# A change to a kernel

A Trainium2 kernel in raw Bass. Each change is traced through the code before it is run; then its result is given, and at the end why.

## The inputs

From the reference program:

~~~python
kernel_name = 'mk_conv_attn_hybrid_d2_conv_nhwc128_r4_824e5c'
~~~

The reference program's inputs, by name, type and shape:

~~~text
x: float32 [16, 16, 16, 32]
L0_conv_w_qkv: float32 [32, 384]
L0_conv_w_out: float32 [128, 32]
L0_conv_b_out: float32 [32]
L0_conv_g_ln: float32 [32]
L0_conv_b_ln: float32 [32]
L1_attn_Wq: float32 [32, 32]
L1_attn_Wk: float32 [32, 32]
L1_attn_Wv: float32 [32, 32]
L1_ffn_W: float32 [32, 32]
L1_ffn_V: float32 [32, 32]
L1_ffn_gamma: float32 [32]
L1_ffn_beta: float32 [32]
~~~

## The kernel

This version passes the check below. Parts that the changes do not touch are left out, as marked.

~~~python
from contextlib import ExitStack
import numpy as np
import concourse.bass as bass
from concourse import mybir
ALU = mybir.AluOpType
ACT = mybir.ActivationFunctionType
F32 = mybir.dt.float32
BF16 = mybir.dt.bfloat16
I32 = mybir.dt.int32
AX_X = mybir.AxisListType.X
P = 128
def conv_attn_rnn(nc, x, w_qkv, w_out, b_out, g_ln, b_ln, w_q, w_k, w_v, w_ffn, v_ffn, gamma, beta, out):
    B, HH, WW, C = x.shape
    T = HH * WW
    G = P // C
    R = B // G
    HALVES = T // P
    HEADS = w_out.shape[0] // C
    TW = HALVES * P
    RC = G * HALVES * C
    ATTN_SCALE = float(C) ** -0.5
    MASKED = -1e30
    EPS = 1e-5
    assert (P, G, R, HALVES, HEADS) == (128, 4, 4, 2, 4)
    STRIDE = 8
    CHUNKS = T // STRIDE
    WARM = 12
    LEAD = -(-WARM // STRIDE)
    STEPS = WARM + STRIDE
    AGREE = 2.0 ** -20
    with ExitStack() as ctx:
        def sb(name, shape, dt=F32):
            return ctx.enter_context(nc.sbuf_tensor(name, shape, dt))
        def sem(name):
            return ctx.enter_context(nc.semaphore(name))
        bank = [ctx.enter_context(nc.psum_tensor(f"bank{i}", [P, 512], F32)) for i in range(8)]
# ... lines 37 to 49 left out
        w_raw = sb("w_raw", [C, 3 * P + 5 * C + 2])
        small4 = sb("small4", [P, 5 * C + 2])
        gam4 = small4[:, 5 * C:5 * C + 1]
        bet4 = small4[:, 5 * C + 1:5 * C + 2]
        small_bd = sb("small_bd", [P, 5, G, C])
        wvT_bd = sb("wvT_bd", [P, P])
# ... lines 56 to 61 left out
        rep_id = sb("rep_id", [C, G, C])
        negid_b = sb("negid_b", [P, P], BF16)
        blockmask = sb("blockmask", [P, HEADS, C])
        groupavg = sb("groupavg", [P, G, C])
# ... lines 66 to 79 left out
        xb = sb("xb", [P, R, G * HALVES, C])
        qmax_b = sb("qmax_b", [P, R, HALVES, G, HEADS], BF16)
        kmax_b = sb("kmax_b", [P, R, G], BF16)
        qshift = sb("qshift", [P, R, P], BF16)
        kshift = sb("kshift", [P, R, P], BF16)
        eqk = sb("eqk", [P, R, G, 512])
        gram = sb("gram", [C + 1, R, G * P])
# ... lines 87 to 129 left out
        s_wsmall = sem("s_wsmall")
        s_rep = sem("s_rep")
        s_wqkv4 = sem("s_wqkv4")
        s_small4 = sem("s_small4")
        s_wout = sem("s_wout")
        s_lnp = sem("s_lnp")
# ... lines 136 to 145 left out
        s_xnk = sem("s_xnk")
        s_xn1 = sem("s_xn1")
        s_xb = sem("s_xb")
        s_wqkb = sem("s_wqkb")
        s_wprep = sem("s_wprep")
        s_wpe = sem("s_wpe")
        s_wev = sem("s_wev")
        s_maxA = sem("s_maxA")
        s_redA = sem("s_redA")
        s_negA = sem("s_negA")
        s_shA = sem("s_shA")
        s_qk = sem("s_qk")
        s_expA = sem("s_expA")
# ... lines 159 to 203 left out
        s_worst = sem("s_worst")
        s_votes = sem("s_votes")
        s_flag = sem("s_flag")
        s_mm = sem("s_mm")
        s_state = sem("s_state")
        s_kept = sem("s_kept")
        def batches(dram, r, h):
            rows = dram.rearrange("(g r) (h q) w c -> r h (q w) g c", g=G, h=HALVES)
            return rows[r, h]
        def place(s):
            at = (s - WARM) // STRIDE
            return (s - WARM) % STRIDE, at, max(0, -at)
        def step_by_step(engine):
            engine.wait_ge(s_flag, 1)
            return engine.If(engine.value_load(again[0:1, 0:1], min_val=0, max_val=P) > 0)
        xbank = [bank[4], bank[5], bank[6], bank[5]]
        assert R == 4
        block = ctx.enter_context(nc.Block())
        @block.sync
        def _(sp):
            def load(r):
                for h in range(HALVES):
                    sp.dma_start(x_tok[:, r, h], batches(x, r, h)).then_inc(s_x[r], 16)
            load(0)
            sp.dma_start(w_raw[:, 0:3 * P], w_qkv).then_inc(s_wraw, 16)
            load(1)
            load(2)
            sp.dma_start(wout_sb[:], w_out).then_inc(s_wout, 16)
            sp.dma_start(brow[C:C + 1, :], b_out.rearrange("(a c) -> a c", a=1)).then_inc(s_wout, 16)
            load(3)
            sp.dma_start(gln_bc[:], g_ln.partition_broadcast(P)).then_inc(s_lnp, 16)
            sp.dma_start(bln_bc[:], b_ln.partition_broadcast(P)).then_inc(s_lnp, 16)
            for n, w in enumerate((w_q, w_k, w_v, w_ffn, v_ffn)):
                sp.dma_start(w_raw[:, 3 * P + n * C:3 * P + (n + 1) * C], w).then_inc(s_wsmall, 16)
            for n, w in enumerate((gamma, beta)):
                at = 3 * P + 5 * C + n
                sp.dma_start(w_raw[:, at:at + 1], w.rearrange("(c a) -> c a", a=1)).then_inc(s_wsmall, 16)
            def store(time):
                for r in range(R):
                    sp.wait_ge(s_fin, time * R + r + 1)
                    for h in range(HALVES):
                        sp.dma_start(batches(out, r, h), out_tok[:, r, h]).then_inc(s_stored, 16)
            store(0)
            with step_by_step(sp):
                store(1)
                sp.wait_ge(s_stored, 2 * 16 * R * HALVES)
            sp.wait_ge(s_stored, 16 * R * HALVES)
        @block.gpsimd
        def _(pool):
            count = [0]
            def link(ins):
                count[0] += 1
                ins.then_inc(s_pool, 1)
                pool.wait_ge(s_pool, count[0])
            def select(t, op, fill, base, pattern, mult=1):
                return pool.affine_select(out=t, in_=t, compare_op=op, fill=fill, base=base,
                                          pattern=pattern, channel_multiplier=mult)
            link(pool.memset(ident[:], 0.0))
            select(ident[:], ALU.not_equal, 1.0, 0, [[-1, P]]).then_inc(s_ident, 1)
            link(pool.memset(rep_id[:], 0.0))
            select(rep_id[:], ALU.not_equal, 1.0, 0, [[0, G], [-1, C]]).then_inc(s_ident, 1)
            link(pool.memset(halfneg[:], -0.5))
            link(pool.memset(sel32[:], 0.0))
            def gn(r):
                pool.wait_ge(s_gnve, r + 1)
                pool.tensor_tensor(gn_rs[:, r:r + 1], gn_ve[:, r:r + 1], halfneg[:, 0:1], ALU.pow).then_inc(s_gnrs, 1)
            def gn_cast(r):
                pool.wait_ge(s_xnT, r + 1)
                pool.tensor_copy(xnT_b[:, r], xnT[:, r]).then_inc(s_xnTb, 1)
            gn(0)
            link(select(sel32[:], ALU.not_equal, 1.0, 0, [[-HEADS, 8], [-1, HEADS], [0, C]]))
            gn(1)
            link(pool.memset(sel4[:], 0.0))
            select(sel4[:], ALU.not_equal, 1.0, 0, [[-1, G], [0, P]]).then_inc(s_const, 1)
            gn(2)
            gn_cast(1)
            link(pool.memset(blockmask[:], 1.0))
            link(select(blockmask[:], ALU.is_ge, 0.0, 0, [[-C, HEADS], [0, C]]))
            select(blockmask[:], ALU.is_ge, 0.0, C - 1, [[C, HEADS], [0, C]], -1).then_inc(s_const, 1)
            gn(3)
            gn_cast(2)
            gn_cast(3)
            pool.wait_ge(s_lnp, 32)
            for r in range(R):
                pool.wait_ge(s_x[r], 16 * HALVES)
                pool.tensor_tensor(xb[:, r], x_tok[:, r].rearrange("p h g c -> p (h g) c"),
                                   bln_bc[:, None, :].broadcast_to([P, 8, C]), ALU.add).then_inc(s_xb, 1)
            link(pool.memset(sel8[:], 0.0))
            link(select(sel8[:], ALU.not_equal, 1.0, 0, [[-1, 8], [0, P]]))
# ... lines 293 to 295 left out
            link(select(mask_st[:], ALU.is_ge, MASKED, 0, [[1, P]], -1))
            link(pool.memset(groupavg[:], 0.0))
            for g in range(G - 1):
                link(select(groupavg[:], ALU.not_equal, 1.0 / G, -C * g, [[0, G], [-1, C]]))
            select(groupavg[:], ALU.not_equal, 1.0 / G, -C * (G - 1), [[0, G], [-1, C]]).then_inc(s_const, 1)
            def heads(r):
                pool.wait_ge(s_z4, G * (r + 1))
                link(pool.tensor_tensor(z4[:, r, :, 0:2 * C], z4[:, r, :, 0:2 * C], z4[:, r, :, 2 * C:4 * C], ALU.add))
                pool.tensor_tensor(z[:, r], z4[:, r, :, 0:C], z4[:, r, :, C:2 * C], ALU.add).then_inc(s_z, 1)
                pool.wait_ge(s_z, r + 1)
                pool.tensor_tensor(zg[:, r], z[:, r], gln_bc[:, None, :].broadcast_to([P, 8, C]),
                                   ALU.mult).then_inc(s_zg, 1)
            def power(n, r):
                pool.wait_ge(s_ve[n], r + 1)
                pool.tensor_tensor(ln_rs[:, n, r], ln_ve[:, n, r], halfneg[:], ALU.pow).then_inc(s_rs[n], 1)
            heads(0)
            power(0, 0)
            heads(1)
            power(1, 0)
            power(0, 1)
            heads(2)
            power(1, 1)
            power(0, 2)
            heads(3)
            power(1, 2)
            power(0, 3)
            power(1, 3)
            for r in range(R):
                power(2, r)
            pool.wait_ge(s_bnve, 1)
            pool.tensor_tensor(bn_sc[:, 1:2], bn_sc[:, 0:1], halfneg[:, 0:1], ALU.pow).then_inc(s_bnrs, 1)
            pool.memset(state[:, :, 0:STRIDE - 1], 0.0).then_inc(s_kept, 1)
            with step_by_step(pool):
                with pool.Fori(0, CHUNKS) as j:
                    pool.wait_ge(s_state, (j + 1) * STRIDE + 1)
                    pool.tensor_copy(ys[:, :, bass.ds(j, 1), :], state[:, :, None, :]).then_inc(s_kept, 1)
        @block.scalar
        def _(act):
            def evac(dst, src, ready, n, done):
                act.wait_ge(ready, n)
                act.copy(dst, src).then_inc(done, 1)
            evac(wqkv4[:], bank[0][:, 0:3 * P], s_rep, 1, s_wqkv4)
            for r in range(R):
                evac(xn1[:, r, :, :, 0:C], xbank[r][:, 0:256].rearrange("p (h g c) -> p h g c", h=2, g=G),
                     s_xnk, r + 1, s_xn1)
            evac(small4[:], bank[7][:, 0:5 * C + 2], s_rep, 2, s_small4)
            def exp_a(r):
                for g in range(G):
                    act.wait_ge(s_qk, r * G + g + 1)
                    act.activation(eqk[:, r, g], bank[g][:], ACT.Exp).then_inc(s_expA, 1)
            def square(n, src, r):
                act.wait_ge(s_sqin[n], r + 1)
                act.activation(sq[:, n, r], src[:, r], ACT.Square).then_inc(s_sq[n], 1)
            def square_z(r):
                act.wait_ge(s_z, r + 1)
                act.activation(sq[:, 0, r], z[:, r], ACT.Square).then_inc(s_sq[0], 1)
            def gram_out(r):
                evac(gram[:, r], bank[4][0:C + 1, :], s_gram, r + 1, s_gramS)
            def project(r):
                evac(tnT[:, r], bank[5][:, 0:TW], s_T, r + 1, s_tnT)
                evac(tnT_b[:, r], bank[5][:, 0:TW], s_T, r + 1, s_tnTb)
                evac(uT[:, r], bank[6][:, 0:TW], s_u, r + 1, s_uT)
                evac(uT_b[:, r], bank[6][:, 0:TW], s_u, r + 1, s_uTb)
                evac(v1[:, r, :, :, 0:C], bank[6][:, 256:512].rearrange("p (h g c) -> p h g c", h=2, g=G),
                     s_u, r + 1, s_v1)
            def values_out(r):
                evac(pvT[:, r], bank[7][:].rearrange("p (b t) -> p b t", b=2), s_pv, 2 * (r + 1), s_pvT)
            def exp_b(r):
                for g in range(G):
                    act.wait_ge(s_st, r * G + g + 1)
                    act.activation(probsT[:, r, g], bank[g][:, 0:3 * P], ACT.Exp).then_inc(s_expB, 1)
            def finish(r):
                evac(tn2T[:, r], bank[4][:, 0:TW], s_T2, r + 1, s_tn2T)
                evac(wxT[:, r], bank[4][:, 0:TW], s_wx, r + 1, s_wxS)
            def square_1(r):
                square(1, tc[:, 0], r)
            def square_2(r):
                square(2, tc[:, 1], r)
            exp_a(0)
            gram_out(0)
            for r in range(1, R):
                if r >= 2:
                    square_z(r - 2)
                exp_a(r)
                if r < R - 1:
                    gram_out(r)
                if r >= 2:
                    square_1(r - 2)
            project(0)
            gram_out(3)
            square_z(2)
            project(1)
            exp_b(0)
            square_z(3)
            square_1(2)
            project(2)
            square_1(3)
            exp_b(1)
            values_out(0)
            project(3)
            square_2(0)
            exp_b(2)
            values_out(1)
            finish(0)
            square_2(1)
            exp_b(3)
            values_out(2)
            finish(1)
            square_2(2)
            values_out(3)
            finish(2)
            square_2(3)
            act.activation(table_in[:], halfneg[:, 0:1], ACT.Sigmoid)
            finish(3)
            for s in range(STEPS):
                m, at, j0 = place(s)
                dst = warm[:, s, :, j0:] if s < WARM else ys[:, :, :, s - WARM]
                if s == 0:
                    act.wait_ge(s_rows, 2)
                    act.wait_ge(s_wxn, 1)
                    src = wxn[:, m, :, 0:CHUNKS - j0]
                else:
                    act.wait_ge(s_pre, s)
                    src = bank[s % 2][:, 0:R * CHUNKS].rearrange("p (r j) -> p r j", r=R)[:, :, j0:]
# ... lines 420 to 427 left out
        def _(dve):
            count = [0]
            def link(ins):
                count[0] += 1
                ins.then_inc(s_dve, 1)
                dve.wait_ge(s_dve, count[0])
            dve.memset(qshift[:], 0.0)
            dve.memset(kshift[:], 0.0)
            dve.memset(sshift[:], 0.0)
            dve.memset(ones_f[:], 1.0)
# ... lines 438 to 441 left out
            dve.tensor_copy(ident_b[:], ident[:])
            link(dve.tensor_scalar(negid_b[:], ident[:], -1.0, None, ALU.mult))
            def gn_stats_of(r):
                dve.wait_ge(s_xT, r + 1)
                link(dve.bn_stats(gn_stats[:, r], xbank[r][:, 0:TW]))
                link(dve.bn_aggr(gn_mv[:, r], gn_stats[:, r]))
                dve.tensor_scalar(gn_ve[:, r:r + 1], gn_mv[:, r, 1:2], EPS, None, ALU.add).then_inc(s_gnve, 1)
            def gn_apply(r):
                dve.wait_ge(s_gnrs, r + 1)
                dve.tensor_scalar(xnT[:, r], xbank[r][:, 0:TW], gn_mv[:, r, 0:1], gn_rs[:, r:r + 1],
                                  ALU.subtract, ALU.mult).then_inc(s_xnT, 1)
            def weights_1():
                dve.wait_ge(s_const, 2)
                dve.wait_ge(s_wout, 32)
                for b in range(G):
                    dve.tensor_copy(ctxo[:, b, :, P:P + HEADS],
                                    blockmask[:, :, 0:1].rearrange("p h o -> p o h").broadcast_to([P, G, HEADS]))
                link(dve.tensor_reduce(wout_sum[:], wout_sb[:], AX_X, ALU.add))
                link(dve.tensor_scalar(wout_sum[:], wout_sum[:], 1.0 / C, None, ALU.mult))
                link(dve.tensor_scalar(wout_c[:], wout_sb[:], wout_sum[:, 0:1], ATTN_SCALE, ALU.subtract, ALU.mult))
                dve.tensor_tensor(wout_bd[:], wout_c[:, None, :].broadcast_to([P, HEADS, C]), blockmask[:],
                                  ALU.mult).then_inc(s_wprep, 1)
                link(dve.tensor_reduce(bsum[C:C + 1, :], brow[C:C + 1, :], AX_X, ALU.add))
                link(dve.tensor_scalar(bsum[C:C + 1, :], bsum[C:C + 1, :], 1.0 / C, None, ALU.mult))
                dve.tensor_scalar(proj[C:C + 1, 0:C], brow[C:C + 1, :], bsum[C:C + 1, 0:1], None, ALU.subtract)
                dve.memset(proj[C:C + 1, P:P + 1], 1.0)
            def weights_2():
                dve.wait_ge(s_wpe, 1)
                dve.tensor_copy(wv_t[:], bank[7][:, 0:C]).then_inc(s_wev, 1)
            def weights_3():
                dve.wait_ge(s_wpe, 2)
                dve.tensor_copy(proj[0:C, 0:P], bank[7][0:C, 0:P]).then_inc(s_wev, 1)
            def weights_4():
                dve.wait_ge(s_small4, 1)
                dve.tensor_tensor(small_bd[:], small4[:, 0:5 * C].rearrange("p (n c) -> p n c", n=5)[:, :, None, :]
                                  .broadcast_to([P, 5, G, C]), blockmask[:, None].broadcast_to([P, 5, G, C]),
                                  ALU.mult).then_inc(s_wprep, 1)
            def weights_5():
                dve.wait_ge(s_wpe, 3)
                dve.tensor_scalar(score_bd[:], bank[7][:, 0:P], ATTN_SCALE, None, ALU.mult)
                dve.tensor_copy(wvT_bd[:], bank[7][:, P:2 * P])
                dve.tensor_copy(wT_bd[:], bank[7][:, 2 * P:3 * P])
                dve.tensor_copy(vT_bd[:], bank[7][:, 3 * P:4 * P]).then_inc(s_wev, 1)
                dve.memset(v1[:, :, :, :, C + 1:], 0.0)
                dve.memset(v1[:, :, :, :, C:C + 1], 1.0)
                dve.memset(warm[:, :, :, 0:LEAD], 0.0).then_inc(s_rows, 1)
            def max_a(r):
                for g in range(G):
                    dve.wait_ge(s_maxA, r * G + g + 1)
                    dve.tensor_reduce(qmax_b[:, r, :, g, :],
                                      bank[g][:, 0:256].rearrange("p (h e d) -> p h e d", h=2, d=C), AX_X, ALU.max)
                    dve.tensor_reduce(kmax_b[:, r, g:g + 1], bank[g][:, 256:512], AX_X, ALU.max).then_inc(s_redA, 1)
            def shift_a(r):
                dve.wait_ge(s_negA, r + 1)
                dve.tensor_copy(qshift[0:32, r], bank[5][0:32, 384:])
                dve.tensor_copy(kshift[0:G, r], bank[6][0:G, 384:]).then_inc(s_shA, 1)
            def contexts(r):
                m = [bank[5 + half][:, 0:272].rearrange("p (g n) -> p g n", g=2) for half in range(2)]
                for half in range(2):
                    dve.wait_ge(s_ctx, 2 * r + half + 1)
                    ins = dve.reciprocal(ksum_r[:, r, 2 * half:2 * half + 2], m[half][:, :, P])
                link(ins)
                for g in range(G):
                    ins = dve.scalar_tensor_tensor(
                        out=ctxo[:, r, g, 0:P], in0=m[g // 2][:, g % 2, 0:P], scalar=ksum_r[:, r, g:g + 1],
                        in1=blockmask[:].rearrange("p h c -> p (h c)"), op0=ALU.mult, op1=ALU.mult)
                    if g % 2:
                        ins.then_inc(s_ctxS, 1)
            def heads(r, gs):
                for g in gs:
                    dve.wait_ge(s_out, r * G + g + 1)
                    o = bank[(7, 4)[g % 2]][:, 0:264].rearrange("p (h n) -> p h n", h=2)
                    rq = qsum_r[:, r, g].rearrange("p (h e) -> p h e", h=2)
                    link(dve.reciprocal(rq, o[:, :, P:P + HEADS]))
                    dve.tensor_tensor(z4[:, r].rearrange("p (h g) (e c) -> p g h e c", h=2, e=HEADS)[:, g],
                                      o[:, :, 0:P].rearrange("p h (e c) -> p h e c", e=HEADS),
                                      rq[:, :, :, None].broadcast_to([P, 2, HEADS, C]), ALU.mult).then_inc(s_z4, 1)
            def bc(t):
                return t[:, :, None].broadcast_to([P, G * HALVES, C])
            def variance(n, r):
                dve.wait_ge(s_sq[n], r + 1)
                link(dve.tensor_reduce(ln_sum[:, n, r], sq[:, n, r], AX_X, ALU.add))
                dve.tensor_scalar(ln_ve[:, n, r], ln_sum[:, n, r], 1.0 / C, EPS, ALU.mult, ALU.add).then_inc(s_ve[n], 1)
            def center(n, src, r):
                link(dve.tensor_reduce(ln_mean[:, n, r], src[:, r], AX_X, ALU.add))
                link(dve.tensor_scalar(ln_mean[:, n, r], ln_mean[:, n, r], 1.0 / C, None, ALU.mult))
                dve.tensor_tensor(tc[:, n - 1, r], src[:, r], bc(ln_mean[:, n, r]), ALU.subtract).then_inc(s_sqin[n], 1)
            def normalize(n, r):
                dve.wait_ge(s_rs[n], r + 1)
                dve.tensor_tensor(tn[:, n - 1, r].rearrange("p h g c -> p (h g) c"), tc[:, n - 1, r],
                                  bc(ln_rs[:, n, r]), ALU.mult).then_inc(s_tn[n - 1], 1)
            def gain(r):
                dve.wait_ge(s_rs[0], r + 1)
                dve.wait_ge(s_zg, r + 1)
                link(dve.tensor_tensor(zg[:, r], zg[:, r], bc(ln_rs[:, 0, r]), ALU.mult))
                dve.wait_ge(s_xb, r + 1)
                link(dve.tensor_tensor(t1[:, r], zg[:, r], xb[:, r], ALU.add))
                center(1, t1, r)
            def max_b(r):
                for g in range(G):
                    dve.wait_ge(s_maxB, r * G + g + 1)
                    dve.tensor_reduce(smax_b[:, r, 0, g:g + 1], bank[g][:, 0:P], AX_X, ALU.max)
                    dve.tensor_reduce(smax_b[:, r, 1, g:g + 1], bank[g][:, P:3 * P], AX_X, ALU.max).then_inc(s_redB, 1)
            def shift_b(r):
                dve.wait_ge(s_negB, r + 1)
                dve.tensor_copy(sshift[0:8, r], bank[5][0:8, 0:P]).then_inc(s_shB, 1)
            def attend(r):
                dve.wait_ge(s_pvk, r + 1)
                pv = bank[7][:].rearrange("p (k n) -> p k n", n=2 * C)
                link(dve.reciprocal(psum_r[:, r], pv[:, :, C]))
                dve.tensor_tensor(attn[:, r], pv[:, :, 0:C], bc(psum_r[:, r]), ALU.mult).then_inc(s_attn, 1)
                dve.wait_ge(s_attn, r + 1)
                link(dve.tensor_tensor(t2[:, r], attn[:, r], t1[:, r], ALU.add))
                center(2, t2, r)
            def wx_stats(r):
                dve.wait_ge(s_wxS, r + 1)
                link(dve.bn_stats(bn_stats[:, r], wxT[:, r]))
            gn_stats_of(0)
            dve.wait_ge(s_wqkv4, 1)
            dve.tensor_copy(wqk4_b[:], wqkv4[:, 0:2 * P]).then_inc(s_wqkb, 1)
            gn_apply(0)
            dve.wait_ge(s_xnT, 1)
            dve.tensor_copy(xnT_b[:, 0], xnT[:, 0]).then_inc(s_xnTb, 1)
            gn_stats_of(1)
            gn_apply(1)
            gn_stats_of(2)
            max_a(0)
            gn_apply(2)
            shift_a(0)
            weights_2()
            gn_stats_of(3)
            weights_1()
            gn_apply(3)
            weights_3()
            weights_4()
            weights_5()
            for r in range(R):
                if r >= 3:
                    normalize(1, r - 3)
                if r >= 2:
                    variance(0, r - 2)
                if r >= 1:
                    heads(r - 1, (0, 1))
                if r + 1 < R:
                    max_a(r + 1)
                    shift_a(r + 1)
                else:
                    gain(r - 2)
                if r >= 1:
                    heads(r - 1, (2, 3))
                if r >= 2 and r + 1 == R:
                    variance(1, r - 2)
                contexts(r)
                if r >= 2 and r + 1 < R:
                    gain(r - 2)
                    variance(1, r - 2)
            normalize(1, 1)
            variance(0, 2)
            max_b(0)
            heads(3, (0, 1))
            shift_b(0)
            heads(3, (2, 3))
            gain(2)
            variance(1, 2)
            normalize(1, 2)
            max_b(1)
            shift_b(1)
            variance(0, 3)
            gain(3)
            variance(1, 3)
            normalize(1, 3)
            for r in range(R):
                if r + 2 < R:
                    max_b(r + 2)
                    shift_b(r + 2)
                attend(r)
                variance(2, r)
                normalize(2, r)
                if r >= 1:
                    wx_stats(r - 1)
            wx_stats(R - 1)
            link(dve.bn_aggr(bn_mv[:], bn_stats[:].rearrange("p r n -> p (r n)")))
            link(dve.tensor_copy(bn_in[:, 0:1], bn_mv[:, 0:1]))
# ... lines 625 to 639 left out
            def residual(time):
                for r in range(R):
                    dve.wait_ge(s_yT, time * R + r + 1)
                    dve.tensor_tensor(
                        out_tok[:, r].rearrange("p h g c -> p (h g c)"), bank[4 + r][:, 0:TW],
                        t2[:, r].rearrange("p k c -> p (k c)"), ALU.add).then_inc(s_fin, 1)
            dve.memset(state[:, :, STRIDE - 1:], 0.0).then_inc(s_state, 1)
            residual(0)
            link(dve.tensor_tensor(diff[:], warm[:, WARM - 1, :, 1:], ys[:, :, 0:CHUNKS - 1, STRIDE - 1], ALU.subtract))
            link(dve.tensor_tensor(diff[:], diff[:], diff[:], ALU.mult))
            link(dve.tensor_reduce(worst[:, 0:1], diff[:].rearrange("p r j -> p (r j)"), AX_X, ALU.max))
            dve.tensor_scalar(worst[:, 1:2], worst[:, 0:1], AGREE ** 2, None, ALU.is_gt).then_inc(s_worst, 1)
            dve.wait_ge(s_votes, 1)
            dve.tensor_copy(again[:], bank[0][0:1, 0:1]).then_inc(s_flag, 1)
            with step_by_step(dve):
                dve.wait_ge(s_stored, 16 * R * HALVES)
                residual(1)
        @block.tensor
        def _(pe):
            def rows(t, g):
                return t[C * g:C * (g + 1)]
            rep = rep_id[:].rearrange("p g c -> p (g c)")
            def x_in(r):
                pe.wait_ge(s_x[r], 16 * HALVES)
                for h in range(HALVES):
                    ins = pe.transpose(xbank[r][:, h * P:(h + 1) * P], x_tok[:, r, h].rearrange("p g c -> p (g c)"),
                                       ident[:])
                ins.then_inc(s_xT, 1)
            def x_back(r):
                pe.wait_ge(s_xnT, r + 1)
                for h in range(HALVES):
                    ins = pe.transpose(xbank[r][:, h * P:(h + 1) * P], xnT[:, r, h * P:(h + 1) * P], ident[:])
                ins.then_inc(s_xnk, 1)
            def value_weights():
                pe.transpose(bank[7][:, 0:C], wqkv4[0:C, 2 * P:3 * P], ident[0:C, 0:C]).then_inc(s_wpe, 1)
            def projection():
                pe.wait_ge(s_wev, 1)
                pe.wait_ge(s_wprep, 1)
                pe.matmul(bank[7][0:C, 0:P], wv_t[:], wout_bd[:].rearrange("p h c -> p (h c)"),
                          start=True, stop=True).then_inc(s_wpe, 1)
            def small_rows():
                pe.wait_ge(s_wsmall, 16 * 7)
                pe.wait_ge(s_wev, 2)
                pe.matmul(bank[7][:, 0:5 * C + 2], rep, w_raw[:, 3 * P:], start=True, stop=True).then_inc(s_rep, 1)
            def small_blocks():
                pe.wait_ge(s_wprep, 2)
                bd = [small_bd[:, n].rearrange("p g c -> p (g c)") for n in range(5)]
                pe.matmul(bank[7][:, 0:P], bd[0], bd[1], start=True, stop=True)
                for n in range(3):
                    ins = pe.transpose(bank[7][:, (n + 1) * P:(n + 2) * P], bd[2 + n], ident[:])
                ins.then_inc(s_wpe, 1)
            def max_a(r):
                if r == 0:
                    pe.wait_ge(s_wqkb, 1)
                pe.wait_ge(s_xnTb, r + 1)
                for h in range(HALVES):
                    for g in range(G):
                        if r and h == 0:
                            pe.wait_ge(s_expA, (r - 1) * G + g + 1)
                        pe.matmul(bank[g][:, h * P:(h + 1) * P], rows(xnT_b, g)[:, r, h * P:(h + 1) * P],
                                  rows(wqk4_b, g)[:, 0:P], start=True, stop=True)
                for g in range(G):
                    pe.matmul(bank[g][:, 256:512], rows(wqk4_b, g)[:, P:2 * P], rows(xnT_b, g)[:, r, :],
                              start=True, stop=True).then_inc(s_maxA, 1)
            def neg_a(r):
                if r == 0:
                    pe.wait_ge(s_xn1, 3)
                pe.wait_ge(s_redA, G * (r + 1))
                pe.matmul(bank[5][0:32, 384:], qmax_b[:, r].rearrange("p h g e -> p (h g e)"), negid_b[:],
                          start=True, stop=True)
                pe.matmul(bank[6][0:G, 384:], kmax_b[:, r], negid_b[:], start=True, stop=True).then_inc(s_negA, 1)
            def queries(r):
                for g in range(G):
                    pe.wait_ge(s_redA, r * G + g + 1)
                    pe.matmul(bank[g][:, 0:256], rows(wqkv4, g)[:, 0:P], rows(xnT, g)[:, r, :],
                              start=True, stop=True)
            def keys(r, h):
                for g in range(G):
                    pe.matmul(bank[g][:, 256 + h * P:256 + (h + 1) * P], rows(xnT, g)[:, r, h * P:(h + 1) * P],
                              rows(wqkv4, g)[:, P:2 * P], start=False, stop=True, skip_group_check=True)
            def shifts_a(r):
                pe.wait_ge(s_shA, r + 1)
                if r == 0:
                    pe.wait_ge(s_const, 1)
                for g in range(G):
                    for h in range(HALVES):
                        pe.matmul(bank[g][:, h * P:(h + 1) * P], sel32[:, h * G + g, :], qshift[:, r],
                                  start=False, stop=True, skip_group_check=True)
                    for h in range(HALVES):
                        ins = pe.matmul(bank[g][:, 256 + h * P:256 + (h + 1) * P], sel4[:, g, :], kshift[:, r],
                                        start=False, stop=True, skip_group_check=True)
                    ins.then_inc(s_qk, 1)
            def grams(r):
                if r:
                    pe.wait_ge(s_z4, G * (r - 1) + 2 if r + 1 < R else G * r)
                for g in range(G):
                    pe.wait_ge(s_expA, r * G + g + 1)
                    for h in range(HALVES):
                        ins = pe.matmul(bank[4][0:C + 1, g * P:(g + 1) * P], xn1[:, r, h, g, :],
                                        eqk[:, r, g, 256 + h * P:256 + (h + 1) * P], start=(h == 0), stop=(h == 1))
                ins.then_inc(s_gram, 1)
            def contexts(r):
                pe.wait_ge(s_gramS, r + 1)
                if r == 0:
                    pe.wait_ge(s_wev, 2)
                    pe.wait_ge(s_xn1, R)
                if r + 1 < R:
                    pe.wait_ge(s_shA, r + 2)
                for g in range(G):
                    ins = pe.matmul(bank[5 + g // 2][:, 136 * (g % 2):136 * (g % 2) + P + 1],
                                    gram[:, r, g * P:(g + 1) * P], proj[:], start=True, stop=True)
                    if g % 2:
                        ins.then_inc(s_ctx, 1)
            def outs(r, gs):
                if r == 0 and gs[0] == 0:
                    pe.wait_ge(s_wev, 3)
                for g in gs:
                    pe.wait_ge(s_ctxS, 2 * r + g // 2 + 1)
                    if r * G + g >= 2:
                        pe.wait_ge(s_z4, r * G + g - 1)
                    if g == 3 and r + 2 < R:
                        pe.wait_ge(s_gramS, r + 2)
                    for h in range(HALVES):
                        ins = pe.matmul(bank[(7, 4)[g % 2]][:, h * 132:(h + 1) * 132], eqk[:, r, g, h * P:(h + 1) * P],
                                        ctxo[:, r, g, :], start=True, stop=True)
                    ins.then_inc(s_out, 1)
            def turn(r):
                if r == 1:
                    pe.wait_ge(s_tnTb, 1)
                if r == 2:
                    pe.wait_ge(s_ctxS, 2 * R)
                if r >= 2:
                    pe.wait_ge(s_shB, r - 1)
                pe.wait_ge(s_tn[0], r + 1)
                for h in range(HALVES):
                    ins = pe.transpose(bank[5][:, h * P:(h + 1) * P], tn[:, 0, r, h].rearrange("p g c -> p (g c)"),
                                       ident[:])
                ins.then_inc(s_T, 1)
            def project(r):
                if r:
                    pe.wait_ge(s_v1, r)
                pe.wait_ge(s_tnT, r + 1)
                pe.matmul(bank[6][:, 0:TW], score_bd[:], tnT[:, r], start=True, stop=True)
                for h in range(HALVES):
                    ins = pe.matmul(bank[6][:, 256 + h * P:256 + (h + 1) * P], tnT[:, r, h * P:(h + 1) * P],
                                    wvT_bd[:], start=True, stop=True)
                ins.then_inc(s_u, 1)
            def max_b(r):
                if r == 0:
                    pe.wait_ge(s_const, 3)
                pe.wait_ge(s_tnTb, r + 1)
                pe.wait_ge(s_uTb, r + 1)
                if r:
                    pe.wait_ge(s_expB, r * G)
                else:
                    pe.wait_ge(s_expA, R * G)
                for h in range(HALVES):
                    for g in range(G):
                        pe.matmul(bank[g][:, h * P:h * P + (h + 1) * P], rows(uT_b, g)[:, r, h * P:(h + 1) * P],
                                  rows(tnT_b, g)[:, r, 0:(h + 1) * P], start=(h == 0), stop=True,
                                  skip_group_check=(h == 1))
                for g in range(G):
                    for h in range(HALVES):
                        ins = pe.matmul(bank[g][:, 2 * h * P:(2 * h + 1) * P], ident_b[:], mask_ts[:],
                                        start=False, stop=True, skip_group_check=True)
                    ins.then_inc(s_maxB, 1)
            def neg_b(r):
                pe.wait_ge(s_redB, G * (r + 1))
                pe.wait_ge(s_tnTb, min(r + 2, R))
                pe.matmul(bank[5][0:8, 0:P], smax_b[:, r].rearrange("p h g -> p (h g)"), negid_b[:],
                          start=True, stop=True).then_inc(s_negB, 1)
            def scores(r, ks):
                for g in range(G):
                    pe.wait_ge(s_redB, r * G + g + 1)
                    pe.matmul(bank[g][:, 256 * ks:256 * ks + TW - ks * P], rows(tnT, g)[:, r, ks * P:(ks + 1) * P],
                              rows(uT, g)[:, r, ks * P:TW], start=(ks == 0), stop=True,
                              skip_group_check=(ks == 1))
            def masks(r):
                for g in range(G):
                    for ks in range(HALVES):
                        pe.matmul(bank[g][:, 256 * ks:256 * ks + P], ident_b[:], mask_st[:],
                                  start=False, stop=True, skip_group_check=True)
            def shifts_b(r):
                pe.wait_ge(s_shB, r + 1)
                for g in range(G):
                    for ks in range(HALVES):
                        for qs in range(ks, HALVES):
                            at = 256 * ks + (qs - ks) * P
                            ins = pe.matmul(bank[g][:, at:at + P], sel8[:, qs * G + g, :], sshift[:, r],
                                            start=False, stop=True, skip_group_check=True)
                    ins.then_inc(s_st, 1)
            def values(r, b):
                if r:
                    pe.wait_ge(s_attn, r)
                else:
                    pe.wait_ge(s_z4, G * R)
                pe.wait_ge(s_v1, r + 1)
                for g in (2 * b, 2 * b + 1):
                    pe.wait_ge(s_expB, r * G + g + 1)
                    for ks in range(HALVES):
                        ins = pe.matmul(bank[7][64 * (g % 2):64 * (g % 2) + 64, b * TW + ks * P:(b + 1) * TW],
                                        v1[:, r, ks, g, :], probsT[:, r, g, 256 * ks:TW + ks * P],
                                        start=(ks == 0), stop=(ks == 1))
                ins.then_inc(s_pv, 1)
            def values_back(r):
                pe.wait_ge(s_pvT, r + 1)
                for h in range(HALVES):
                    for b in range(2):
                        ins = pe.transpose(bank[7][:, (2 * h + b) * P:(2 * h + b + 1) * P],
                                           pvT[:, r, b, h * P:(h + 1) * P], ident[:])
                ins.then_inc(s_pvk, 1)
            def keep_awake(n, columns=512):
                for _ in range(n):
                    pe.matmul(bank[7][:, 0:columns], ident_b[:], sel8[:, 0:columns // P, :], start=True, stop=True)
            def turn_2(r):
                pe.wait_ge(s_tn[1], r + 1)
                if r:
                    pe.wait_ge(s_wxS, r)
                for h in range(HALVES):
                    ins = pe.transpose(bank[4][:, h * P:(h + 1) * P], tn[:, 1, r, h].rearrange("p g c -> p (g c)"),
                                       ident[:])
                ins.then_inc(s_T2, 1)
            def ffn(r):
                pe.wait_ge(s_tn2T, r + 1)
                pe.matmul(bank[4][:, 0:TW], wT_bd[:], tn2T[:, r], start=True, stop=True).then_inc(s_wx, 1)
            pe.wait_ge(s_ident, 2)
            x_in(0)
            pe.wait_ge(s_wraw, 16)
            pe.matmul(bank[0][:, 0:3 * P], rep, w_raw[:, 0:3 * P], start=True, stop=True).then_inc(s_rep, 1)
            x_in(1)
            x_in(2)
            x_back(0)
            pe.wait_ge(s_wqkv4, 1)
            max_a(0)
            value_weights()
            x_back(1)
            queries(0)
            x_back(2)
            neg_a(0)
            keys(0, 0)
            keys(0, 1)
            shifts_a(0)
            x_in(3)
            projection()
            x_back(3)
            small_rows()
            small_blocks()
            for r in range(R):
                if r >= 1:
                    outs(r - 1, (0, 1))
                if r + 1 < R:
                    max_a(r + 1)
                    grams(r)
                    queries(r + 1)
                    neg_a(r + 1)
                    outs(r - 1, (2,) if r else ())
                    keys(r + 1, 0)
                    outs(r - 1, (3,) if r else ())
                    contexts(r)
                    keys(r + 1, 1)
                    shifts_a(r + 1)
                else:
                    turn(0)
                    outs(r - 1, (2, 3))
                    project(0)
                    grams(r)
                    pe.wait_ge(s_tnTb, 1)
                    pe.wait_ge(s_v1, 1)
                    contexts(r)
            max_b(0)
            pe.wait_ge(s_ctxS, 2 * R)
            turn(1)
            outs(3, (0, 1))
            scores(0, 0)
            neg_b(0)
            project(1)
            scores(0, 1)
            outs(3, (2, 3))
            masks(0)
            shifts_b(0)
            for r in range(R):
                if r >= 1:
                    values(r - 1, 0)
                if r + 1 < R:
                    max_b(r + 1)
                if r >= 1:
                    values(r - 1, 1)
                if r + 2 < R:
                    turn(r + 2)
                if r >= 2:
                    turn_2(r - 2)
                if r + 1 < R:
                    scores(r + 1, 0)
                if r + 1 < R:
                    neg_b(r + 1)
                if r >= 1:
                    values_back(r - 1)
                if r + 2 < R:
                    project(r + 2)
                if r >= 2:
                    ffn(r - 2)
                if r + 1 < R:
                    scores(r + 1, 1)
# ... lines 943 to 952 left out
            pe.matmul(bank[6][:, 0:2], groupavg[:].rearrange("p g c -> p (g c)"), bn_in[:],
                      start=True, stop=True).then_inc(s_bnp, 1)
            keep_awake(6)
            def part(s):
                return bank[s % 2][:, 0:R * CHUNKS].rearrange("p (r j) -> p r j", r=R)
            def inputs(s):
                m, at, j0 = place(s)
                if s >= 3:
                    pe.wait_ge(s_y, s - 1)
                if s < STRIDE:
                    pe.wait_ge(s_wxn, s + 1)
                pe.matmul(part(s)[:, :, j0:], ident[:], wxn[:, m, :, j0 + at:CHUNKS + at], start=True, stop=False)
            inputs(1)
            for s in range(1, STEPS):
                j0 = place(s)[2]
                src = warm[:, s - 1, :, j0:] if s <= WARM else ys[:, :, :, s - 1 - WARM]
                pe.wait_ge(s_y, s)
                pe.matmul(part(s)[:, :, j0:], vT_bd[:], src, start=False, stop=True).then_inc(s_pre, 1)
                if s + 1 < STEPS:
                    inputs(s + 1)
                    keep_awake(1, P)
            def back(time):
                for r in range(R):
                    if time:
                        pe.wait_ge(s_fin, R)
                    else:
                        pe.wait_ge(s_y, STEPS)
                    for h in range(HALVES):
                        js = slice(h * CHUNKS // 2, (h + 1) * CHUNKS // 2)
                        ins = pe.transpose(bank[4 + r][:, h * P:(h + 1) * P],
                                           ys[:, r, js].rearrange("p j m -> p (j m)"), ident[:])
                    ins.then_inc(s_yT, 1)
            back(0)
            pe.wait_ge(s_worst, 1)
            pe.matmul(bank[0][0:1, 0:1], worst[:, 1:2], ones_f[:], start=True, stop=True).then_inc(s_votes, 1)
            with step_by_step(pe):
                with pe.Fori(0, CHUNKS) as j:
                    for m in range(STRIDE):
                        pe.matmul(bank[m % 4][:, 0:R], ident[:], wxn[:, m, :, bass.ds(j, 1)], start=True, stop=False)
                        pe.wait_ge(s_state, j * STRIDE + (m + 1))
                        pe.matmul(bank[m % 4][:, 0:R], vT_bd[:], state[:, :, (m + STRIDE - 1) % STRIDE],
                                  start=False, stop=True).then_inc(s_mm, 1)
                pe.wait_ge(s_kept, CHUNKS + 1)
                back(1)
_INS = ["x", "L0_conv_w_qkv", "L0_conv_w_out", "L0_conv_b_out", "L0_conv_g_ln", "L0_conv_b_ln", "L1_attn_Wq",
        "L1_attn_Wk", "L1_attn_Wv", "L1_ffn_W", "L1_ffn_V", "L1_ffn_gamma", "L1_ffn_beta"]
def kernel(**inputs):
# ... lines 1000 to 1003 left out
    for name in _INS:
        a = np.ascontiguousarray(inputs[name])
        arrays[f"in_{name}_dram"] = a
        args.append(nc.dram_tensor(f"in_{name}_dram", a.shape, mybir.dt.from_np(a.dtype), kind="ExternalInput").ap())
    shape = np.asarray(inputs["x"]).shape
    args.append(nc.dram_tensor("out_0_dram", shape, F32, kind="ExternalOutput").ap())
    conv_attn_rnn(nc, *args)
    r = _run(nc, [arrays], core_ids=[0])
    return r.results[0]["out_0_dram"]
~~~

## The check

Each version is built for the chip and then run in the instruction-level simulator with its race detector on. The run must end, and the outputs must be finite and agree with the reference within bounds. A version can fail by a data race, a semaphore race, a deadlock, NaN or inf, wrong values, a read of memory that it has not written, or a refusal by the build. The simulator fills memory that was never written with NaN and refuses most reads of bytes that still belong to an earlier tile. The race detector takes semaphore waits and drains, with what follows from them, as order. Queue order serves between TensorE's matmuls and transposes, except in the row-tile case below; on another engine it does not order a compute instruction's write after an earlier compute instruction's read, whatever the distance. It also counts as data races, when nothing orders them, two engines on one PSUM bank and 32-partition quadrant, reads included; two matmuls from different row tiles of one tiling mode into one bank and quadrant; and two Pool instructions in which different Q7 cores both read or both write the same 16 partitions, the cores being counted from each operand's start partition. A wait on an engine's compute instruction covers its earlier compute instructions. Most reads of SBUF or PSUM bytes last written under another tensor's name are refused, padding included.

## Change 1, to the kernel above

~~~diff
--- before.py
+++ after.py
@@ -218,6 +218,8 @@
             return engine.If(engine.value_load(again[0:1, 0:1], min_val=0, max_val=P) > 0)
         xbank = [bank[4], bank[5], bank[6], bank[5]]
         assert R == 4
+        def neg_banks(r):
+            return (bank[7], bank[7]) if r == 0 else (bank[5], bank[5])
         block = ctx.enter_context(nc.Block())
         @block.sync
         def _(sp):
@@ -271,8 +273,8 @@
                 pool.wait_ge(s_xnT, r + 1)
                 pool.tensor_copy(xnT_b[:, r], xnT[:, r]).then_inc(s_xnTb, 1)
             gn(0)
+            gn(1)
             link(select(sel32[:], ALU.not_equal, 1.0, 0, [[-HEADS, 8], [-1, HEADS], [0, C]]))
-            gn(1)
             link(pool.memset(sel4[:], 0.0))
             select(sel4[:], ALU.not_equal, 1.0, 0, [[-1, G], [0, P]]).then_inc(s_const, 1)
             gn(2)
@@ -310,8 +312,8 @@
                 pool.tensor_tensor(ln_rs[:, n, r], ln_ve[:, n, r], halfneg[:], ALU.pow).then_inc(s_rs[n], 1)
             heads(0)
             power(0, 0)
+            power(1, 0)
             heads(1)
-            power(1, 0)
             power(0, 1)
             heads(2)
             power(1, 1)
@@ -335,10 +337,9 @@
                 act.wait_ge(ready, n)
                 act.copy(dst, src).then_inc(done, 1)
             evac(wqkv4[:], bank[0][:, 0:3 * P], s_rep, 1, s_wqkv4)
-            for r in range(R):
+            def xn1_out(r):
                 evac(xn1[:, r, :, :, 0:C], xbank[r][:, 0:256].rearrange("p (h g c) -> p h g c", h=2, g=G),
                      s_xnk, r + 1, s_xn1)
-            evac(small4[:], bank[7][:, 0:5 * C + 2], s_rep, 2, s_small4)
             def exp_a(r):
                 for g in range(G):
                     act.wait_ge(s_qk, r * G + g + 1)
@@ -371,8 +372,12 @@
                 square(1, tc[:, 0], r)
             def square_2(r):
                 square(2, tc[:, 1], r)
+            for r in range(3):
+                xn1_out(r)
             exp_a(0)
+            xn1_out(3)
             gram_out(0)
+            evac(small4[:], bank[7][:, 0:5 * C + 2], s_rep, 2, s_small4)
             for r in range(1, R):
                 if r >= 2:
                     square_z(r - 2)
@@ -493,8 +498,8 @@
                     dve.tensor_reduce(kmax_b[:, r, g:g + 1], bank[g][:, 256:512], AX_X, ALU.max).then_inc(s_redA, 1)
             def shift_a(r):
                 dve.wait_ge(s_negA, r + 1)
-                dve.tensor_copy(qshift[0:32, r], bank[5][0:32, 384:])
-                dve.tensor_copy(kshift[0:G, r], bank[6][0:G, 384:]).then_inc(s_shA, 1)
+                dve.tensor_copy(qshift[0:32, r], neg_banks(r)[0][0:32, 384:])
+                dve.tensor_copy(kshift[0:G, r], neg_banks(r)[1][0:G, 256:384]).then_inc(s_shA, 1)
             def contexts(r):
                 m = [bank[5 + half][:, 0:272].rearrange("p (g n) -> p g n", g=2) for half in range(2)]
                 for half in range(2):
@@ -566,15 +571,13 @@
             gn_apply(1)
             gn_stats_of(2)
             max_a(0)
+            weights_2()
             gn_apply(2)
             shift_a(0)
-            weights_2()
             gn_stats_of(3)
             weights_1()
             gn_apply(3)
             weights_3()
-            weights_4()
-            weights_5()
             for r in range(R):
                 if r >= 3:
                     normalize(1, r - 3)
@@ -585,26 +588,25 @@
                 if r + 1 < R:
                     max_a(r + 1)
                     shift_a(r + 1)
-                else:
+                if r == 0:
+                    weights_4()
+                    weights_5()
+                if r >= 2:
                     gain(r - 2)
+                    variance(1, r - 2)
                 if r >= 1:
                     heads(r - 1, (2, 3))
-                if r >= 2 and r + 1 == R:
-                    variance(1, r - 2)
                 contexts(r)
-                if r >= 2 and r + 1 < R:
-                    gain(r - 2)
-                    variance(1, r - 2)
             normalize(1, 1)
             variance(0, 2)
             max_b(0)
             heads(3, (0, 1))
             shift_b(0)
-            heads(3, (2, 3))
             gain(2)
             variance(1, 2)
+            max_b(1)
             normalize(1, 2)
-            max_b(1)
+            heads(3, (2, 3))
             shift_b(1)
             variance(0, 3)
             gain(3)
@@ -661,6 +663,8 @@
             rep = rep_id[:].rearrange("p g c -> p (g c)")
             def x_in(r):
                 pe.wait_ge(s_x[r], 16 * HALVES)
+                if r == 3:
+                    pe.wait_ge(s_xn1, 2)
                 for h in range(HALVES):
                     ins = pe.transpose(xbank[r][:, h * P:(h + 1) * P], x_tok[:, r, h].rearrange("p g c -> p (g c)"),
                                        ident[:])
@@ -703,11 +707,11 @@
                               start=True, stop=True).then_inc(s_maxA, 1)
             def neg_a(r):
                 if r == 0:
-                    pe.wait_ge(s_xn1, 3)
+                    pe.wait_ge(s_wev, 1)
                 pe.wait_ge(s_redA, G * (r + 1))
-                pe.matmul(bank[5][0:32, 384:], qmax_b[:, r].rearrange("p h g e -> p (h g e)"), negid_b[:],
+                pe.matmul(neg_banks(r)[0][0:32, 384:], qmax_b[:, r].rearrange("p h g e -> p (h g e)"), negid_b[:],
                           start=True, stop=True)
-                pe.matmul(bank[6][0:G, 384:], kmax_b[:, r], negid_b[:], start=True, stop=True).then_inc(s_negA, 1)
+                pe.matmul(neg_banks(r)[1][0:G, 256:384], kmax_b[:, r], negid_b[:], start=True, stop=True).then_inc(s_negA, 1)
             def queries(r):
                 for g in range(G):
                     pe.wait_ge(s_redA, r * G + g + 1)
@@ -730,6 +734,8 @@
                                         start=False, stop=True, skip_group_check=True)
                     ins.then_inc(s_qk, 1)
             def grams(r):
+                if r == 0:
+                    pe.wait_ge(s_xn1, 1)
                 if r:
                     pe.wait_ge(s_z4, G * (r - 1) + 2 if r + 1 < R else G * r)
                 for g in range(G):
@@ -874,24 +880,27 @@
             value_weights()
             x_back(1)
             queries(0)
+            neg_a(0)
             x_back(2)
-            neg_a(0)
             keys(0, 0)
+            x_in(3)
             keys(0, 1)
             shifts_a(0)
-            x_in(3)
             projection()
-            x_back(3)
-            small_rows()
-            small_blocks()
             for r in range(R):
                 if r >= 1:
                     outs(r - 1, (0, 1))
                 if r + 1 < R:
                     max_a(r + 1)
+                    if r == 0:
+                        x_back(3)
                     grams(r)
+                    if r == 0:
+                        small_rows()
                     queries(r + 1)
                     neg_a(r + 1)
+                    if r == 0:
+                        small_blocks()
                     outs(r - 1, (2,) if r else ())
                     keys(r + 1, 0)
                     outs(r - 1, (3,) if r else ())
@@ -914,7 +923,6 @@
             neg_b(0)
             project(1)
             scores(0, 1)
-            outs(3, (2, 3))
             masks(0)
             shifts_b(0)
             for r in range(R):
@@ -922,6 +930,8 @@
                     values(r - 1, 0)
                 if r + 1 < R:
                     max_b(r + 1)
+                if r == 0:
+                    outs(3, (2, 3))
                 if r >= 1:
                     values(r - 1, 1)
                 if r + 2 < R:
~~~

### Trace

1. Hunks in order.
- `neg_banks(r)`: bank 7 twice for r=0, bank 5 twice otherwise.
- Pool: `gn(1)` moves before the `sel32` select. `power(1, 0)` moves before `heads(1)`.
- ACT: `xn1_out(3)` moves after `exp_a(0)`. The `small4` evacuation moves after `gram_out(0)`.
- DVE `shift_a`: reads columns 384:512 and 256:384 of `neg_banks(r)`.
- DVE order: `weights_2` moves earlier. `weights_4` and `weights_5` move after `shift_a(1)`. `gain` and `variance(1, ...)` move before `heads(r - 1, (2, 3))`. In the tail, `max_b(1)` moves before `normalize(1, 2)`, and `heads(3, (2, 3))` comes after both.
- PE waits: `x_in(3)` gains `s_xn1` 2, `neg_a(0)` takes `s_wev` 1 in place of `s_xn1` 3, and `grams(0)` gains `s_xn1` 1.
- PE order: `neg_a(0)`, `x_in(3)`, `x_back(3)`, `small_rows`, `small_blocks` and `outs(3, (2, 3))` move.

2. Is bank 7 free for `neg_a(0)`? `value_weights` wrote its columns 0:32, and DVE reads them in `weights_2`, which increments `s_wev`. The new wait `s_wev` 1 covers that read. DVE reaches `weights_2` after `max_a(0)`, and `s_wpe` 1 comes from `value_weights`, earlier on PE. `shift_a(0)` then reads 0:32 rows of columns 384:512 and 0:4 rows of columns 256:384, exactly what the two matmuls wrote. `projection` writes bank 7 after `shifts_a(0)`, whose `pe.wait_ge(s_shA, r + 1)` orders it behind those reads. Both matmuls write fp32 within one bank, and neither accumulates, so the second `start=True` clearing the bits costs no data. Closed.

3. Does bank 5 hold both shifts for r=1..3 without touching context data? `contexts(r)` uses columns 0:265, overlapping 256:384. `neg_a(r+1)` waits for `s_redA` G*(r+2). DVE's `max_a(r+1)` follows `contexts(r-1)`, so the earlier contexts have been read. PE `contexts(r)` waits `s_shA` r+2 before overwriting the new shifts. This pair is ordered.

4. Who else reads bank 5 around `neg_a(1)`? `xbank[3]` is bank 5. ACT's `xn1_out(3)` reads `[:, 0:256]` after `s_xnk` 4, behind four exponentials. PE at r=0 runs `max_a(1)`, `x_back(3)`, `grams(0)`, `small_rows`, `queries(1)`, `neg_a(1)`.
- `grams(0)` waits `s_xn1` 1 and `s_expA` up to 4. The fourth exponential precedes `xn1_out(3)`.
- `small_rows` waits `s_wev` 2, which comes from `weights_3` on DVE, with no later ACT dependency.
- `neg_a(1)` waits `s_redA` 8, from DVE `max_a(1)`, which depends on `s_maxA` only.
- The `s_xn1` R wait is in `contexts(0)`, later. The old ordering went through `s_wprep` 2 and `s_small4`, but `small_blocks` now follows `neg_a(1)`.
So ACT's read of bank 5, quadrant 0, and PE's write there have no printed order. The Trainium skill's PSUM page says different columns in one bank and quadrant still collide. This is a fault by ordering. In typical timing the short ACT copy probably ends under the eight gram matmuls and four query matmuls.

5. Start-up waits. `x_in(3)` waits `s_xn1` 2, which needs `x_back(0)` and `x_back(1)`, both earlier on PE. DVE's use of bank 5 for r=1 ended before `x_back(1)`, through `s_xnT` 2. Pool's early `gn(1)` needs `s_gnve` 2, and DVE gives it without needing `sel32`. `x_back(2)` needs `gn_apply(2)`, before `shift_a(0)` as it was, with no loop. `projection` needs `s_wprep` 1 from `weights_1`, which follows `gn_stats_of(3)`. That in turn needs `x_in(3)`, already before `projection`. No cycle here.

6. Small weights. `small_rows` increments `s_rep` to 2. ACT evacuates after `gram_out(0)`, which needs `grams(0)`, earlier on PE. DVE's `weights_4` follows `shift_a(1)`, whose `s_negA` 2 is given by PE before `small_blocks`. `small_blocks` then meets `s_wprep` 2, and `weights_5` meets `s_wpe` 3. No wait loops back.

7. Does DVE's earlier `variance(1, r - 2)` block? At r=2 it needs `s_sq[1]` 1, from ACT's `square_1(0)`, after `exp_a(2)` and `gram_out(2)`. PE `grams(2)` waits `s_z4` 6, and `heads(1, (0, 1))` already gave 6. At r=3, `variance(1, 1)` needs `square_1(1)`, which follows `exp_a(3)`, fed by PE iteration 2. Pool's `power(1, 0)` gets `s_ve[1]` 1 at DVE r=2 before `heads(1, (2, 3))`. Then Pool `heads(1)` gets `s_z4` 8 and `power(0, 1)` follows. These close.

8. The DVE tail beside the Pool list. The DVE order after the loop is `normalize(1, 1)`, `variance(0, 2)`, `max_b(0)`, `heads(3, (0, 1))`, `shift_b(0)`, `gain(2)`, `variance(1, 2)`, `max_b(1)`, `normalize(1, 2)`, `heads(3, (2, 3))`. The Pool order is `heads(2)`, `power(1, 1)`, `power(0, 2)`, `heads(3)`, `power(1, 2)`.
Is `s_rs[1]` 3 available at `normalize(1, 2)`? The function has `dve.wait_ge(s_rs[n], r + 1)`, so it waits for 3. The only increments come from `power(1, 0)`, `power(1, 1)` and `power(1, 2)`, so the third is `power(1, 2)`.
Pool reaches that only after `heads(3)`, which begins `pool.wait_ge(s_z4, G * (r + 1))`, that is 16. `s_z4` rises once per DVE head group. After `heads(2, (2, 3))` it is 12, and after `heads(3, (0, 1))` it is 14. Values 15 and 16 come only from `heads(3, (2, 3))`, queued behind `normalize(1, 2)`.
DVE therefore waits for Pool while Pool waits for DVE. `power(1, 0)` moving earlier adds no increment, so the count stays at 2. Before the change `heads(3, (2, 3))` stood ahead of `gain(2)`, giving 16 in time.

9. Remaining move on PE: `outs(3, (2, 3))` after `max_b(1)`. `max_b(1)` needs `s_expB` 4, from `exp_b(0)`, fed by `shifts_b(0)`. The `s_z4` 13 and 14 waits inside `outs` are met by `heads(3, (0, 1))`. PE can produce these outputs, but that does not advance DVE past its own wait.

10. Weighing. The bank 5 pair of step 4 lacks an order and arises earlier, but its overlap depends on timing. The cycle of step 8 holds on every schedule: DVE at `s_rs[1]` 3, Pool at `s_z4` 16. The forecast is a hang, with the bank conflict report as the alternative.

Verdict before the run: it deadlocks (chance of passing: 2 in 100).

### Result

The version failed with a data race.

~~~text
PsumBankConflict: PSUM bank conflict (core 0): PE WRITE(bank5) and the earlier Activation READ(bank5) both use PSUM bank 5, partitions 0-31, and nothing orders them: the earlier instruction is Activation instruction #9 and engine PE is only synchronized with Activation instructions through #8.
Prior Instruction I-304 : ACT TensorCopy wait:S[s_xnk]>=4 out=[dt.float32@xn1_set+792:[[1056, 128], [33, 8], [1, 32]]] in=[dt.float32@bank5_set:[[512, 128], [1, 256]]]  update:S[s_xn1]++1
Current Instruction I-1225 :  PE Matmult wait:S[s_redA]>=8 out=[dt.float32@bank5_set+384:[[512, 32], [1, 128]]] in=[dt.bfloat16@negid_b_set:[[128, 128], [1, 128]], dt.bfloat16@qmax_b_set+32:[[128, 128], [1, 32]]] start_tensor_calc=True stop_tensor_calc=True tile_size=(128, 32) tile_position=(0, 0) 
~~~

## Trying a fix

Step 4 found the pair: I-304 is `xn1_out(3)`, Activation instruction #9, and I-1225 is the first matmul of `neg_a(1)`; PE is synchronized only through #8. A wait for `s_xn1` at R there orders them. Step 8's cycle needs repair too: `normalize(1, 2)` stands before `heads(3, (2, 3))`. It also closes earlier: `variance(1, 2)` needs `square_1(2)`, behind `square_z(3)`, which needs `s_z4` 16.

~~~diff
--- before.py
+++ after.py
@@ -603,9 +603,9 @@
             heads(3, (0, 1))
             shift_b(0)
+            heads(3, (2, 3))
             gain(2)
             variance(1, 2)
             max_b(1)
             normalize(1, 2)
-            heads(3, (2, 3))
             shift_b(1)
             variance(0, 3)
@@ -709,4 +709,6 @@
                 if r == 0:
                     pe.wait_ge(s_wev, 1)
+                elif r == 1:
+                    pe.wait_ge(s_xn1, R)
                 pe.wait_ge(s_redA, G * (r + 1))
                 pe.matmul(neg_banks(r)[0][0:32, 384:], qmax_b[:, r].rearrange("p h g e -> p (h g e)"), negid_b[:],
~~~

`x_back(3)` precedes `neg_a(1)` on PE and ACT needs only that and `exp_a(0)`, so the new wait closes no cycle. `heads(3, (2, 3))` needs `outs(3, (2, 3))`, behind `max_b(1)` on PE, which needs `exp_b(0)` and thus only `shift_b(0)` from DVE, already done. Then `s_z4` reaches 16 before `variance(1, 2)`. The remaining risk is the left-out end of the PE loop or another bank pair hidden by the first report; a pass is likely. Chance of passing: 88 in 100.

The patched version passed the check.

The pass confirms both edits together; neither was tested alone, and the patched version was not run on a chip. The wait cures the race and makes the `s_xn1` R wait in `contexts(0)` redundant. The other edit gives up the late DVE place of `heads(3, (2, 3))`. Mending the ACT and Pool lists instead could keep it. "only `shift_b(0)` from DVE" is too narrow: `project(1)`, ahead of `exp_b(0)`, also needs `normalize(1, 1)`, already queued.

## Why change 1 failed

The deciding rule, in the check and in the Trainium skill's PSUM page, is one bank and quadrant, reads included; disjoint columns do not help. On a chip an overlap raises `PSUM_COLLISION` and can corrupt the read. Whether the two overlap in time there was not run.

In the passing kernel the `small4` evacuation followed all four `xn1` copies, and `small_blocks` waited for it through `s_small4` and `s_wprep` 2 before `neg_a(1)`. The change moved both. A second order was lost as well: the four `xn1` copies also stood ahead of `exp_a(0)`, so the `s_expA` waits in `max_a(1)` and `grams(0)` covered them. With `xn1_out(3)` behind the exponentials, those waits reach only Activation instruction #8, one short of the copy. Step 4 names only the first path as the old ordering; either path alone would have been enough.

The trace in hindsight. Step 4 found the reported pair. Step 10 then ranked it below the hang because "its overlap depends on timing". That was the wrong measure: the detector judges order by semaphores, and the stated check counts two engines on one bank and quadrant without such an order as a data race. The missing order was therefore certain, and it is met in the first loop trip, long before the tail.

Step 8's cycle is real in the printed order, though no run showed it, but its stopping place is wrong. `square_z(3)` needs `s_z` 4, from Pool's `heads(3)`. So DVE stops already in `variance(1, 2)`, at `s_sq[1]` 3, before `normalize(1, 2)`. Step 8 never traced the ACT list. It also calls three increments of `s_rs[1]` the only ones; `power(1, 3)` gives a fourth, but the third is still `power(1, 2)`.

The patched version has neither blockage: `heads(3, (2, 3))` again stands ahead of `gain(2)` on DVE, so 16 is reached before either wait.

To carry over. When an evacuation is moved later on its queue, recount which of that engine's instructions each wait before the next write to its bank and quadrant really covers. Rank a missing order by where it is met in the program, not by whether it would overlap in time.
